# Start-up of the three-layer cross-network kernel: rebalancing of the first block's work across engines, and a new order for step 0

A Trainium2 kernel in raw Bass, reviewed for correctness before it was run.

## The reference

~~~python
import numpy as np
import jax
import jax.numpy as jnp
def _softmax(x, axis=-1):
    return jax.nn.softmax(x, axis=axis)
def _gelu(x):
    return jax.nn.gelu(x, approximate=True)
def _silu(x):
    return jax.nn.silu(x)
def _sigmoid(x):
    return jax.nn.sigmoid(x)
def _layernorm(x, axis=-1, eps=1e-05):
    m = jnp.mean(x, axis=axis, keepdims=True)
    v = jnp.var(x, axis=axis, keepdims=True)
    return (x - m) / jnp.sqrt(v + eps)
def _scatter_add(tgt, idx, src, axis=0):
    return tgt.at[idx].add(src)
def _segment_sum(src, seg, n):
    return jax.ops.segment_sum(src, seg, n)
kernel_name = 'mk_rec_standalone_d1_rec_r8_55eb64'
def setup_inputs(seed: int=0):
    np.random.seed(seed)
    _w = jnp.asarray
    def _rec_inputs():
        import jax
        import jax.numpy as jnp
        _rk = jax.random.key(seed)
        r_x = -0.000849101 + 1.0004 * jax.random.normal(jax.random.fold_in(_rk, 1), (512, 39, 16), jnp.float32)
        return r_x
    r_x = _rec_inputs()
    def _L0_rec_setup():
        import jax, jax.numpy as jnp
        import numpy as np
        LAYER_SIZES = [128, 128, 128]
        F0 = 39
        D = 16
        B = 256
        key = jax.random.key(seed)
        ks = jax.random.split(key, 4)
        field_nums = [F0, LAYER_SIZES[0] // 2, LAYER_SIZES[1] // 2]
        x = jax.random.normal(ks[0], (B, F0, D), dtype=jnp.float32)
        W0 = jax.random.normal(ks[1], (F0 * field_nums[0], LAYER_SIZES[0]), dtype=jnp.float32) * 0.05
        W1 = jax.random.normal(ks[2], (F0 * field_nums[1], LAYER_SIZES[1]), dtype=jnp.float32) * 0.05
        W2 = jax.random.normal(ks[3], (F0 * field_nums[2], LAYER_SIZES[2]), dtype=jnp.float32) * 0.05
        b0 = jnp.zeros((LAYER_SIZES[0],), jnp.float32)
        b1 = jnp.zeros((LAYER_SIZES[1],), jnp.float32)
        b2 = jnp.zeros((LAYER_SIZES[2],), jnp.float32)
        return {'x': x, 'W0': W0, 'W1': W1, 'W2': W2, 'b0': b0, 'b1': b1, 'b2': b2}
    _L0_rec_all = _L0_rec_setup()
    _L0_rec_in = {k: v for k, v in _L0_rec_all.items() if k in ('W0', 'W1', 'W2', 'b0', 'b1', 'b2')}
    del _L0_rec_all
    return {'r_x': r_x, 'L0_rec_W0': _L0_rec_in['W0'], 'L0_rec_W1': _L0_rec_in['W1'], 'L0_rec_W2': _L0_rec_in['W2'], 'L0_rec_b0': _L0_rec_in['b0'], 'L0_rec_b1': _L0_rec_in['b1'], 'L0_rec_b2': _L0_rec_in['b2']}
def reference(r_x, L0_rec_W0, L0_rec_W1, L0_rec_W2, L0_rec_b0, L0_rec_b1, L0_rec_b2):
    import jax
    import jax.numpy as jnp
    def _L0_rec_ref(x, W0, W1, W2, b0, b1, b2):
        import jax, jax.numpy as jnp
        import numpy as np
        LAYER_SIZES = [128, 128, 128]
        F0 = 39
        D = 16
        B = 256
        Ws = [W0, W1, W2]
        bs = [b0, b1, b2]
        h = x
        outs = []
        n_layers = len(LAYER_SIZES)
        for i, S in enumerate(LAYER_SIZES):
            Fk = h.shape[1]
            Wr = Ws[i].reshape(F0, Fk, S)
            out = jax.nn.relu(jnp.einsum('bfd,bgd,fgs->bsd', x, h, Wr) + bs[i][None, :, None])
            if i != n_layers - 1:
                h, direct = (out[:, :S // 2], out[:, S // 2:])
            else:
                direct = out
            outs.append(direct)
        result = jnp.concatenate(outs, axis=1)
        return jnp.sum(result, axis=-1)
    y = _L0_rec_ref(r_x, L0_rec_W0, L0_rec_W1, L0_rec_W2, L0_rec_b0, L0_rec_b1, L0_rec_b2)
    return y
_drawn_inputs = setup_inputs
def setup_inputs(seed=0):
    import zlib
    import numpy as np
    out = dict(_drawn_inputs(seed))
    spreads = {'L0_rec_b0': (0.0, 0.308), 'L0_rec_b1': (0.0, 0.481), 'L0_rec_b2': (0.0, 0.486)}
    factors = {}
    for name, (base, spread) in spreads.items():
        noise = np.random.default_rng([zlib.crc32(name.encode()), seed]).standard_normal(out[name].shape)
        drawn = base * np.exp(spread * noise) if base else spread * noise
        out[name] = jnp.asarray(drawn.astype(out[name].dtype))
    for name, factor in factors.items():
        out[name] = (out[name] * factor).astype(out[name].dtype)
    return out
~~~

## The kernel before

This version passed the check below.

~~~python
from contextlib import ExitStack
import concourse.bass as bass
from concourse import mybir
F32 = mybir.dt.float32
F32R = mybir.dt.float32r
ALU = mybir.AluOpType
ACT = mybir.ActivationFunctionType
AX_X = mybir.AxisListType.X
FIELDS = 39
DIM = 16
BATCH = 512
SIZE = 128
HALF = SIZE // 2
COLS = BATCH * DIM
N = 512
BLOCKS = COLS // N
PAIRS = BLOCKS // 2
LOOP = 4
assert LOOP % 2 == 0 and (BLOCKS - 4) % LOOP == 0
BB = N // DIM
T0 = -(-FIELDS * (FIELDS - 1) // 2 // 128) + 1
LOW_WEIGHTS = 64
SQUARE_FIELD = [*range(FIELDS), *range(LOW_WEIGHTS - FIELDS), *range(FIELDS), *range(LOW_WEIGHTS - FIELDS, FIELDS)]
T12 = -(-FIELDS // 2)
G = 2
TILES = (T0, T12, T12)
KINDS = ("VPWS", "PWPWPPVPPV", "PPWPVPPWPV")
G12 = len(KINDS[1])
SCHEDULE = "111112100122221001212222"
ORDER_0 = "11W 13W 10W 12V 16P 14W 15P 17W 18P 19V 00W 01P 02W 03S"
ORDER_1 = ("22W 27W 20W 21W 10P 11W 23P 12P 13W 24V 14P 25P 00V 01P 02W 15P 03S 16V 17P 18P 19V 26P "
           "28P 29V")
XREP_AT_0, SQUARE_AT_0, SQUARE_LOW_AT_0 = 9, 10, 12
XREP_AT_1, SQUARE_AT_1, SQUARE_LOW_AT_1 = 9, 10, 14
RELU0_AT_1 = 4
SPLIT2_AT_1 = 0
UNDER1_AT, UNDER2_AT = (0, 8), (1, 6)
WHOLE_RING, RAW_RING, HI_RING, LO_RING = 4, 4, 6, 4
V_LAG = 2
WARM = 12
BETWEEN = 10
XREP_AT = 5
SQUARE_AT = 9
SQUARE_LOW_AT = 12
RELU0_AT = 21
RELU1_AT = 0
RELU2_AT = 3
SUM1_AT = 7
SUM2_AT = 8
assert KINDS[1][-1] == KINDS[2][-1] == "V"
def steps(schedule):
    seen, full = [0, 0, 0], []
    for c in schedule:
        layer = int(c)
        full.append((layer, seen[layer], KINDS[layer][seen[layer]]))
        seen[layer] += 1
    assert seen == [len(k) for k in KINDS]
    return full
STEP = steps(SCHEDULE)
BEGIN = {-1: [(0, g, "W") for g in range(len(KINDS[0]))],
         0: [(int(e[0]), int(e[1]), e[2]) for e in ORDER_0.split()],
         1: [(int(e[0]), int(e[1]), e[2]) for e in ORDER_1.split()]}
def order(j):
    if isinstance(j, int):
        return [e for e in BEGIN.get(j, STEP) if 0 <= j + (1, 0, -1)[e[0]] < BLOCKS]
    return STEP
def before(kinds, j, pos):
    here = sum(e[2] in kinds for e in order(j)[:pos])
    if isinstance(j, int):
        return here + sum(e[2] in kinds for i in range(-1, j) for e in order(i))
    return before(kinds, 3, 0) + (j - 3) * sum(e[2] in kinds for e in STEP) + here
def at(j, name):
    return {"xrep": {0: XREP_AT_0, 1: XREP_AT_1}, "square": {0: SQUARE_AT_0, 1: SQUARE_AT_1},
            "square_low": {0: SQUARE_LOW_AT_0, 1: SQUARE_LOW_AT_1}}[name].get(
                j if isinstance(j, int) else 3, {"xrep": XREP_AT, "square": SQUARE_AT, "square_low": SQUARE_LOW_AT}[name])
def first_of(j, layer):
    return next(g for l, g, _ in order(j) if l == layer)
def tiles_of(layer, g):
    return range(G * g, min(G * g + G, TILES[layer]))
def rows_of(layer, t):
    if layer == 0:
        return 128 if t < T0 - 1 else len(SQUARE_FIELD)
    return 128
def row_fields():
    fields = [f for f in range(FIELDS) for _ in range(3)]
    return fields + list(range(128 - len(fields)))
def pair_places():
    fields = row_fields()
    room = [[(p, t) for t in range(T0 - 1) for p in range(128) if fields[p] == f] for f in range(FIELDS)]
    held = [[] for _ in range(FIELDS)]
    def put(pair, tried):
        for f in pair:
            if f not in tried:
                tried.add(f)
                if len(held[f]) < len(room[f]):
                    held[f].append(pair)
                    return True
                for other in list(held[f]):
                    if put(other, tried):
                        held[f].remove(other)
                        held[f].append(pair)
                        return True
        return False
    for a in range(FIELDS):
        for b in range(a + 1, FIELDS):
            assert put((a, b), set())
    return [(p, t, f, pair[0] + pair[1] - f) for f in range(FIELDS) for (p, t), pair in zip(room[f], held[f])]
def weight_places():
    place, n = {}, {"split": 0, "whole": 0}
    for layer, g, kind in sorted(STEP):
        for t in tiles_of(layer, g):
            if kind != "W":
                place[layer, t] = n["split"]
                n["split"] += 1
            elif layer:
                place[layer, t] = n["whole"]
                n["whole"] += 1
            else:
                place[layer, t] = t
    return place, n["split"], n["whole"]
PLACE, N_SPLIT, N_WHOLE = weight_places()
SPLIT_TILES = [[t for l, g, k in sorted(STEP) if l == layer and k != "W" for t in tiles_of(l, g)]
               for layer in range(3)]
SPLIT_FROM = [PLACE[layer, ts[0]] for layer, ts in enumerate(SPLIT_TILES)]
SPLIT_COUNT = [len(ts) for ts in SPLIT_TILES]
SPLIT0 = [(PLACE[0, tiles_of(0, g)[0]], tiles_of(0, g)) for g, k in enumerate(KINDS[0]) if k != "W"]
WHOLE_FROM = [None] + [min(PLACE[layer, t] for g, k in enumerate(KINDS[layer]) if k == "W" for t in tiles_of(layer, g))
                       for layer in (1, 2)]
FOLD = (range(0, G), range(G, 2 * G), range(2 * G, T0))
assert sorted(e[:2] for e in BEGIN[1]) == sorted(e[:2] for e in STEP)
assert sorted(e[:2] for e in BEGIN[0]) == sorted(e[:2] for e in STEP if e[0] < 2)
assert len(SPLIT0) > 0 and SPLIT_COUNT[1] <= 16 and SPLIT_COUNT[2] <= 16
def cin(nc, x, x0, w0a, w0b, w0c, w1, w2, w1_whole, w2_whole, b, out):
    with ExitStack() as ctx:
        def sb(name, shape, dt=F32):
            return ctx.enter_context(nc.sbuf_tensor(name, shape, dt))
        def psum(name, shape):
            return ctx.enter_context(nc.psum_tensor(name, shape, F32))
        def sem(name):
            return ctx.enter_context(nc.semaphore(name))
        w0_tail = sb("w0_tail", [128, T0 - 2 * G, SIZE])
        w_whole = sb("w_whole", [128, N_WHOLE, SIZE])
        w_hi = sb("w_hi", [128, N_SPLIT, SIZE], F32R)
        w_lo = sb("w_lo", [128, N_SPLIT, SIZE], F32R)
        bias = sb("bias", [128, 3])
        xfirst = sb("xfirst", [128, 1 + T0, N])
        xshift = xfirst[:, 1:1 + T0, :]
        xwide = sb("xwide", [128, 2, T12, N])
        z_whole = sb("z_whole", [128, WHOLE_RING, G, N])
        z_raw = sb("z_raw", [128, RAW_RING, G, N])
        z_hi = sb("z_hi", [128, HI_RING, G, N], F32R)
        z_lo = sb("z_lo", [128, LO_RING, G, N], F32R)
        squares = sb("squares", [128, N], F32R)
        direct = sb("direct", [128, 2, N])
        last = sb("last", [128, N])
        sums01 = sb("sums01", [128, BATCH])
        sums2 = sb("sums2", [128, BATCH])
        acc = [psum(f"acc{l}", [128, N]) for l in range(3)]
        h = [psum("h0", [128, N]), psum("h1", [128, N])]
        xrep_psum = psum("xrep_psum", [128, N])
        z_psum = psum("z_psum", [128, G, N])
        stage = [None, xwide[:, 1, T12 - 4:T12, :].rearrange("p a (b s) -> p (a b) s", s=SIZE),
                 xwide[:, 1, T12 - 8:T12 - 4, :].rearrange("p a (b s) -> p (a b) s", s=SIZE)]
        w0_head = sums2[:].rearrange("p (t s) -> p t s", s=SIZE)
        zeros = z_hi[:, HI_RING - 1, 0, :]
        w0_parts = z_raw[:].rearrange("p a g n -> p (a g n)")
        w0_part = [w0_parts[:, 2 * ts[0] * SIZE:2 * (ts[-1] + 1) * SIZE].rearrange("p (e t s) -> p e t s", e=2, s=SIZE)
                   for ts in FOLD]
        w0_in = [sem(f"w0_in{k}") for k in range(len(FOLD))]
        w0_folded = sem("w0_folded")
        w_staged = [None, sem("w1_staged"), sem("w2_staged")]
        w_whole_in = [None, sem("w1_whole_in"), sem("w2_whole_in")]
        w_hi_made = sem("w_hi_made")
        w_lo_made = sem("w_lo_made")
        w0_third_made = sem("w0_third_made")
        w1_lo_made = sem("w1_lo_made")
        w2_lo_made = sem("w2_lo_made")
        bias_in = sem("bias_in")
        xfirst_in = sem("xfirst_in")
        xlast_in = sem("xlast_in")
        xfirst_head_in = [sem("xfirst_head_in0"), sem("xfirst_head_in1")]
        xw_in = [[sem(f"xw_in{p}_{g}") for g in range(G12)] for p in range(2)]
        made = {k: sem(f"z_made_{k}") for k in "WPV"}
        hi_made = sem("hi_made")
        lo_made = {"P": sem("lo_made_P"), "V": sem("lo_made_V")}
        square_x_in = sem("square_x_in")
        square_made = sem("square_made")
        square_lo_made = sem("square_lo_made")
        square_used = sem("square_used")
        whole_used = sem("whole_used")
        split_used = sem("split_used")
        xrep_ready = sem("xrep_ready")
        h_ready = [sem("h0_ready"), sem("h1_ready")]
        acc_read = [sem(f"acc_read{l}") for l in range(3)]
        summed = sem("summed")
        zero_set = sem("zero_set")
        zeros_made = sem("zeros_made")
        out_sent = sem("out_sent")
        def step_of(pair, par):
            return 2 * pair + 1 + par
        def slot(kinds, pair, par, pos, ring):
            j = step_of(pair, par)
            return before(kinds, j if isinstance(j, int) else 3 + par, pos) % ring
        for kinds, ring in (("W", WHOLE_RING), ("P", RAW_RING), ("PV", HI_RING), ("PV", LO_RING)):
            assert LOOP * sum(e[2] in kinds for e in STEP) % ring == 0
        def w0_of(ts):
            first, tensor = (0, w0_head) if ts[-1] < 2 * G else (2 * G, w0_tail)
            return tensor[:, ts[0] - first:ts[-1] + 1 - first, :]
        def has_squares(j):
            return not isinstance(j, int) or (0, len(KINDS[0]) - 1, "S") in order(j)
        def place_of(j, layer):
            return [e[:2] for e in order(j)].index((layer, len(KINDS[layer]) - 1))
        def made_all(j, layer):
            at = max(i for i, e in enumerate(order(j)) if e[0] == layer and e[2] != "S")
            kind = order(j)[at][2]
            return made[kind], before(kind, j, at) + 1
        def ready(eng, semaphore, value):
            if not isinstance(value, int) or value > 0:
                eng.wait_ge(semaphore, value)
        def take(eng, z, hi, lo, layer, g):
            n = len(tiles_of(layer, g))
            return eng.tensor_tensor(lo[:, 0:n, :], z[:, 0:n, :], hi[:, 0:n, :].bitcast(F32), ALU.subtract)
        block = ctx.enter_context(nc.Block())
        @block.sync
        def _(sp):
            def load_first(j, landed, slots=range(1 + T0), tile=xfirst):
                src = bass.AP(x0.tensor, x0.offset + 128 * (1 + T0) * N * j + N * slots[0],
                              [[(1 + T0) * N, 128], [1, len(slots) * N]])
                sp.dma_start(tile[:, slots[0]:slots[-1] + 1, :], src).then_inc(landed, 16)
            def load_wide(j, half, g):
                src = bass.AP(x.tensor, x.offset + 128 * T12 * N * j + 128 * G * N * g, [[G * N, 128], [1, G * N]])
                sp.dma_start(xwide[:, half, G * g:G * (g + 1), :], src).then_inc(xw_in[half][g], 16)
            def refill(pair, par):
                j = step_of(pair, par)
                for pos, (layer, g, kind) in enumerate(order(j)):
                    if layer == 0 and g == len(KINDS[0]) - 1 and not (isinstance(j, int) and j + 2 >= BLOCKS):
                        sp.wait_ge(*made_all(j, 0))
                        load_first(j + 2, xfirst_in, range(0, T0))
                        if kind == "S":
                            sp.wait_ge(square_lo_made, before("S", j, pos) + 1)
                        load_first(j + 2, square_x_in, range(T0, 1 + T0))
                    if layer == 2 and not (isinstance(j, int) and j + 1 >= BLOCKS):
                        sp.wait_ge(made[kind], before(kind, j, pos) + 1)
                        load_wide(j + 1, par, g)
            load_first(0, xfirst_head_in[0], range(0, 1 + G))
            sp.dma_start(w0_part[0], w0a).then_inc(w0_in[0], 16)
            sp.dma_start(w0_part[1], w0b).then_inc(w0_in[1], 16)
            load_first(0, xfirst_head_in[1], range(1 + G, 1 + 2 * G))
            sp.dma_start(w0_part[2], w0c).then_inc(w0_in[2], 16)
            sp.dma_start(bias[:], b).then_inc(bias_in, 16)
            load_first(0, xfirst_in, range(1 + 2 * G, T0))
            load_first(0, xlast_in, range(T0, 1 + T0))
            wide = [g for layer, g, _ in order(0) if layer == 1]
            load_wide(0, 0, wide[0])
            sp.dma_start(w_whole[:, 0:WHOLE_FROM[2], :], w1_whole).then_inc(w_whole_in[1], 16)
            load_wide(0, 0, wide[1])
            sp.dma_start(stage[1][:, 0:SPLIT_COUNT[1], :], w1).then_inc(w_staged[1], 16)
            for g in wide[2:]:
                load_wide(0, 0, g)
            sp.wait_ge(*made_all(-1, 0))
            load_first(1, xfirst_head_in[0], range(0, 1 + G))
            load_first(1, xfirst_head_in[1], range(1 + G, 1 + 2 * G))
            load_first(1, xfirst_in, range(1 + 2 * G, T0))
            load_first(1, square_x_in, range(T0, 1 + T0))
            sp.dma_start(stage[2][:, 0:SPLIT_COUNT[2], :], w2).then_inc(w_staged[2], 16)
            sp.dma_start(w_whole[:, WHOLE_FROM[2]:N_WHOLE, :], w2_whole).then_inc(w_whole_in[2], 16)
            for g in range(G12 - 4):
                load_wide(1, 1, g)
            sp.wait_ge(*made_all(0, 0))
            load_first(2, xfirst_in, range(0, T0))
            sp.wait_ge(w1_lo_made, 2)
            sp.wait_ge(whole_used, before("W", 0, 8))
            for g in range(G12 - 2, G12):
                load_wide(1, 1, g)
            sp.wait_ge(square_lo_made, 1)
            load_first(2, square_x_in, range(T0, 1 + T0))
            sp.wait_ge(w2_lo_made, 2)
            sp.wait_ge(whole_used, before("W", 1, 4))
            for g in range(G12 - 4, G12 - 2):
                load_wide(1, 1, g)
            for par in range(2):
                refill(0, par)
            with sp.Fori(1, PAIRS - 2) as pair:
                for par in range(2):
                    refill(pair, par)
            for par in range(2):
                refill(PAIRS - 2, par)
            done = BATCH - BB
            sp.wait_ge(summed, 2 * BLOCKS - 1)
            sp.dma_start(out[0:HALF, :], sums01[HALF:SIZE, :]).then_inc(out_sent, 16)
            sp.dma_start(out[HALF:SIZE, :], sums01[0:HALF, :]).then_inc(out_sent, 16)
            sp.dma_start(out[SIZE:2 * SIZE, 0:done], sums2[:, 0:done]).then_inc(out_sent, 16)
            sp.wait_ge(summed, 2 * BLOCKS + 1)
            sp.dma_start(out[SIZE:2 * SIZE, done:BATCH], sums2[:, done:BATCH]).then_inc(out_sent, 16)
            sp.wait_ge(out_sent, 64)
        @block.vector
        def _(dve):
            def products(pair, par, pos):
                j = step_of(pair, par)
                layer, g, kind = order(j)[pos]
                if kind == "S":
                    return
                n = len(tiles_of(layer, g))
                rows = rows_of(layer, G * g)
                if layer == 0:
                    if isinstance(j, int) and j == -1:
                        if g < len(xfirst_head_in):
                            dve.wait_ge(xfirst_head_in[g], 16)
                        elif g == len(xfirst_head_in):
                            dve.wait_ge(xfirst_in, 16)
                        else:
                            dve.wait_ge(xlast_in, 16)
                    elif isinstance(j, int) and j == 0:
                        if g == 0:
                            dve.wait_ge(xrep_ready, 1)
                        if g < len(xfirst_head_in):
                            dve.wait_ge(xfirst_head_in[g], 32)
                        else:
                            dve.wait_ge(xfirst_in, 32)
                    elif g == 0:
                        dve.wait_ge(xrep_ready, j + 1)
                        dve.wait_ge(xfirst_in, 16 * (j + 2))
                    if isinstance(j, int) and j < 0:
                        in0 = xfirst[0:rows, 0:1, :].to_broadcast([rows, n, N])
                    else:
                        in0 = xrep_psum[0:rows, None, :].to_broadcast([rows, n, N])
                    in1 = xshift[0:rows, G * g:G * g + n, :]
                    if g == len(KINDS[0]) - 1:
                        in0 = in1
                elif layer == 1:
                    if g == first_of(j, 1):
                        dve.wait_ge(h_ready[0], 2 * (j + 1))
                    dve.wait_ge(xw_in[1 - par % 2][g], 16 * (pair + par // 2 + par % 2 + 1))
                    in0 = h[0][:, None, :].to_broadcast([128, n, N])
                    in1 = xwide[:, 1 - par % 2, G * g:G * g + n, :]
                else:
                    if g == first_of(j, 2):
                        dve.wait_ge(h_ready[1], 2 * j)
                    in0 = h[1][:, None, :].to_broadcast([128, n, N])
                    in1 = xwide[:, par % 2, G * g:G * g + n, :]
                number = before(kind, j, pos)
                if kind == "W":
                    ready(dve, whole_used, number - WHOLE_RING + 1)
                    dst = z_whole[0:rows, slot("W", pair, par, pos, WHOLE_RING), 0:n, :]
                elif kind == "P":
                    ready(dve, lo_made["P"], number - RAW_RING + 1)
                    dst = z_raw[0:rows, slot("P", pair, par, pos, RAW_RING), 0:n, :]
                else:
                    ready(dve, lo_made["V"], number)
                    dst = z_psum[0:rows, 0:n, :]
                nc.vector.tensor_tensor(dst, in0, in1, ALU.mult).then_inc(made[kind], 1)
            def subtract(pair, par, pos):
                j = step_of(pair, par)
                layer, g, _ = order(j)[pos]
                number = before("PV", j, pos)
                dve.wait_ge(hi_made, number + 1)
                ready(dve, split_used, number - LO_RING + 1)
                take(nc.vector, z_psum,
                     z_hi[:, slot("PV", pair, par, pos, HI_RING)],
                     z_lo[:, slot("PV", pair, par, pos, LO_RING)], layer, g).then_inc(lo_made["V"], 1)
            def sum_direct(j, half):
                dve.wait_ge(acc_read[1], j + 1)
                nc.vector.tensor_reduce(sums01[:, bass.ds(BB * j, BB)],
                                        direct[:, half, :].rearrange("p (b d) -> p b d", d=DIM),
                                        AX_X, ALU.add).then_inc(summed, 1)
            def sum_last(j):
                dve.wait_ge(acc_read[2], j + 1)
                nc.vector.tensor_reduce(sums2[:, bass.ds(BB * j, BB)],
                                        last[:].rearrange("p (b d) -> p b d", d=DIM),
                                        AX_X, ALU.add).then_inc(summed, 1)
            def sum_last_half(k):
                dve.wait_ge(acc_read[2], BLOCKS + k)
                first = BB * (BLOCKS - 1) + BB // 2 * k
                nc.vector.tensor_reduce(sums2[:, first:first + BB // 2],
                                        last[:, N // 2 * k:N // 2 * (k + 1)].rearrange("p (b d) -> p b d", d=DIM),
                                        AX_X, ALU.add).then_inc(summed, 1)
            def step(pair, par):
                j = step_of(pair, par)
                late = []
                if (not isinstance(j, int) or j > 1) and order(j - 1)[-1][2] == "V":
                    late.append((V_LAG - 1, *((pair, par - 1) if par else (pair - LOOP // 2, LOOP - 1)), len(order(j - 1)) - 1))
                for pos, (layer, g, kind) in enumerate(order(j)):
                    while late and (kind == "V" or pos > late[0][0]):
                        subtract(*late.pop(0)[1:])
                    if isinstance(j, int) and (j, pos) == UNDER1_AT:
                        split_under(1, w1_lo_made, len(SPLIT0) + 1)
                    if isinstance(j, int) and (j, pos) == UNDER2_AT:
                        split_under(2, w2_lo_made, len(SPLIT0) + 2)
                    if pos == SUM1_AT and not (isinstance(j, int) and j < 1):
                        sum_direct(j - 1, par % 2)
                    if pos == SUM2_AT and not (isinstance(j, int) and j < 2):
                        sum_last(j - 2)
                    products(pair, par, pos)
                    if kind == "V":
                        late.append((pos + (1 if isinstance(j, int) and j == 0 else V_LAG), pair, par, pos))
                kept = order(j)[-1][2] == "V" and not (isinstance(j, int) and j == 0)
                for p in late[:-1] if kept else late:
                    subtract(*p[1:])
            def split_under(layer, made_low, hi_count):
                under, n = slice(HALF, 128), SPLIT_COUNT[layer] - 1
                dve.wait_ge(w_hi_made, hi_count)
                nc.vector.tensor_tensor(w_hi[under, SPLIT_FROM[layer] + n, :], stage[layer][under, n, :],
                                        w_hi[under, SPLIT_FROM[layer] + n, :].bitcast(F32),
                                        ALU.subtract).then_inc(made_low, 1)
            def fold(k):
                ts = FOLD[k]
                dve.wait_ge(w0_in[k], 16)
                nc.vector.tensor_tensor(w0_of(ts), w0_part[k][:, 0], w0_part[k][:, 1], ALU.add).then_inc(w0_folded, 1)
            zero = z_whole[:, WHOLE_RING - 1, 0, :]
            nc.vector.memset(zero, 0.0).then_inc(zero_set, 1)
            dve.wait_ge(zero_set, 1)
            nc.vector.tensor_copy(zeros, zero).then_inc(zeros_made, 1)
            dve.wait_ge(zeros_made, 1)
            products(-1, 0, 0)
            fold(0)
            fold(1)
            products(-1, 0, 1)
            fold(2)
            for pos in range(2, len(order(-1))):
                products(-1, 0, pos)
            a, third = SPLIT0[-1][0], slice(LOW_WEIGHTS, LOW_WEIGHTS + FIELDS)
            dve.wait_ge(w_hi_made, len(SPLIT0))
            nc.vector.tensor_tensor(w_hi[third, a, :], w0_of([T0 - 1])[third, 0, :], w_hi[third, a, :].bitcast(F32),
                                    ALU.subtract).then_inc(w0_third_made, 1)
            step(-1, 1)
            for par in range(2):
                step(0, par)
            with dve.Fori(0, (BLOCKS - 4) // LOOP) as turn:
                for par in range(LOOP):
                    step(LOOP // 2 * turn + 1, par)
            for par in range(2):
                step(PAIRS - 1, par)
            subtract(PAIRS - 1, 1, len(order(BLOCKS)) - 1)
            for k in range(2):
                sum_last_half(k)
        @block.gpsimd
        def _(pool):
            def subtract(pair, par, pos):
                j = step_of(pair, par)
                layer, g, _ = order(j)[pos]
                number = before("PV", j, pos)
                if has_squares(j) and not any(e[2] == "P" for e in order(j)[at(j, "square_low"):pos]) and pos >= at(j, "square_low"):
                    pool.wait_ge(square_lo_made, before("S", j, place_of(j, 0)) + 1)
                pool.wait_ge(hi_made, number + 1)
                ready(pool, split_used, number - LO_RING + 1)
                take(nc.gpsimd, z_raw[:, slot("P", pair, par, pos, RAW_RING)],
                     z_hi[:, slot("PV", pair, par, pos, HI_RING)],
                     z_lo[:, slot("PV", pair, par, pos, LO_RING)], layer, g).then_inc(lo_made["P"], 1)
            def square_low(j):
                n = before("S", j, place_of(j, 0))
                pool.wait_ge(lo_made["P"], before("P", j, at(j, "square_low")))
                pool.wait_ge(square_made, 2 * n + 2)
                nc.gpsimd.tensor_tensor(squares[0:FIELDS, :], xshift[0:FIELDS, T0 - 1, :],
                                        squares[0:FIELDS, :].bitcast(F32), ALU.subtract).then_inc(square_lo_made, 1)
            def step(pair, par):
                j = step_of(pair, par)
                for pos, (layer, g, kind) in enumerate(order(j)):
                    if isinstance(j, int) and j == 1 and pos == SPLIT2_AT_1:
                        split_layer(2, len(SPLIT0) + 2).then_inc(w2_lo_made, 1)
                    if pos == at(j, "square_low") and has_squares(j):
                        square_low(j)
                    if kind == "P":
                        subtract(pair, par, pos)
            def split(raw, a, n, rows, hi_count):
                pool.wait_ge(w_hi_made, hi_count)
                return nc.gpsimd.tensor_tensor(w_lo[0:rows, a:a + n, :], raw, w_hi[0:rows, a:a + n, :].bitcast(F32),
                                               ALU.subtract)
            def split_layer(layer, hi_count):
                n = SPLIT_COUNT[layer] - 1
                return split(stage[layer][:, 0:n, :], SPLIT_FROM[layer], n, 128, hi_count)
            for i, (a, ts) in enumerate(SPLIT0[:-1]):
                split(w0_of(ts), a, len(ts), 128, i + 1).then_inc(w_lo_made, 1)
            split_layer(1, len(SPLIT0) + 1).then_inc(w1_lo_made, 1)
            step(-1, 1)
            for par in range(2):
                step(0, par)
            with pool.Fori(0, (BLOCKS - 4) // LOOP) as turn:
                for par in range(LOOP):
                    step(LOOP // 2 * turn + 1, par)
            for par in range(2):
                step(PAIRS - 1, par)
        @block.tensor
        def _(pe):
            def contract(pair, par, pos):
                j = step_of(pair, par)
                layer, g, kind = order(j)[pos]
                ts = tiles_of(layer, g)
                last_g = g == len(KINDS[layer]) - 1
                first_g = g == first_of(j, layer)
                bank = 0 if isinstance(j, int) and (layer, j) == (2, BLOCKS) else layer
                dst = acc[bank][:, :]
                number = before(kind, j, pos)
                def matmul(w, z, t, first, final):
                    rows = rows_of(layer, t)
                    if w is None:
                        weights = w0_of([t])[0:rows, 0, :]
                    else:
                        weights = w[0:rows, PLACE[layer, t] - (SPLIT_FROM[layer] if w is stage[layer] else 0), :]
                    return nc.tensor.matmul(dst, weights, z[0:rows, t - G * g, :],
                                            start=first and first_g and t == G * g,
                                            stop=final and t == TILES[layer] - 1)
                stacked = ts[-1] if layer and last_g else None
                if first_g:
                    if isinstance(j, int) and (layer, j) == (2, BLOCKS):
                        pe.wait_ge(acc_read[0], BLOCKS)
                    else:
                        ready(pe, acc_read[layer], j + (1, 0, -1)[layer])
                if kind == "W":
                    pe.wait_ge(made["W"], number + 1)
                    z = z_whole[:, slot("W", pair, par, pos, WHOLE_RING)]
                    w = None if layer == 0 else w_whole
                    if layer and isinstance(j, int) and j == layer - 1 and g == first_of(j, layer):
                        pe.wait_ge(w_whole_in[layer], 16)
                    if layer and KINDS[layer][g] != "W":
                        pe.wait_ge(w_staged[layer], 16)
                        w = stage[layer]
                    for t in ts:
                        mm = matmul(w, z, t, True, True)
                    mm.then_inc(whole_used, 1)
                    return
                if isinstance(j, int) and layer == 0 and j in (0, 1):
                    pe.wait_ge(w_lo_made, len(SPLIT0) - 1)
                    pe.wait_ge(w0_third_made, 1)
                if isinstance(j, int) and (layer, j) == (1, 0):
                    pe.wait_ge(w1_lo_made, 2)
                if isinstance(j, int) and (layer, j) == (2, 1):
                    pe.wait_ge(w2_lo_made, 2)
                if kind == "S":
                    pe.wait_ge(square_lo_made, number + 1)
                    matmul(w_hi, squares[:, None, :], ts[0], True, True).then_inc(square_used, 1)
                    return
                pe.wait_ge(hi_made, before("PV", j, pos) + 1)
                hi = z_hi[:, slot("PV", pair, par, pos, HI_RING)]
                for t in ts:
                    matmul(w_hi, hi, t, True, False)
                for t in ts:
                    if t != stacked:
                        matmul(w_lo, hi, t, False, False)
                pe.wait_ge(lo_made[kind], number + 1)
                lo = z_lo[:, slot("PV", pair, par, pos, LO_RING)]
                for t in ts:
                    mm = matmul(w_hi, lo, t, False, True)
                mm.then_inc(split_used, 1)
            def step(pair, par):
                for pos in range(len(order(step_of(pair, par)))):
                    contract(pair, par, pos)
            pe.wait_ge(zeros_made, 1)
            for _ in range(WARM):
                nc.tensor.matmul(acc[2][:, :], zeros[:, 0:SIZE], zeros, start=True, stop=True)
            for pos in range(len(order(-1))):
                if pos < len(FOLD):
                    pe.wait_ge(w0_folded, pos + 1)
                contract(-1, 0, pos)
            for _ in range(BETWEEN):
                nc.tensor.matmul(acc[2][:, :], zeros[:, 0:SIZE], zeros, start=True, stop=True)
            step(-1, 1)
            for par in range(2):
                step(0, par)
            with pe.Fori(0, (BLOCKS - 4) // LOOP) as turn:
                for par in range(LOOP):
                    step(LOOP // 2 * turn + 1, par)
            for par in range(2):
                step(PAIRS - 1, par)
        @block.scalar
        def _(act):
            def high_part(pair, par, pos):
                j = step_of(pair, par)
                layer, g, kind = order(j)[pos]
                n = len(tiles_of(layer, g))
                rows = rows_of(layer, G * g)
                act.wait_ge(made[kind], before(kind, j, pos) + 1)
                ready(act, split_used, before("PV", j, pos) - HI_RING + 1)
                if kind == "P":
                    src = z_raw[0:rows, slot("P", pair, par, pos, RAW_RING), 0:n, :]
                else:
                    src = z_psum[0:rows, 0:n, :]
                nc.scalar.copy(z_hi[0:rows, slot("PV", pair, par, pos, HI_RING), 0:n, :], src).then_inc(hi_made, 1)
            def relu(dst, src, layer, rows):
                return nc.scalar.activation(dst, src, ACT.Relu, bias=bias[rows, layer:layer + 1])
            def wait_acc(layer, j):
                at = place_of(j, layer)
                if order(j)[at][2] == "W":
                    act.wait_ge(whole_used, before("W", j, at) + 1)
                elif order(j)[at][2] == "S":
                    act.wait_ge(square_used, before("S", j, at) + 1)
                else:
                    act.wait_ge(split_used, before("PV", j, at) + 1)
            def copy_xrep(j):
                if isinstance(j, int) and j == 0:
                    act.wait_ge(xfirst_head_in[0], 32)
                else:
                    act.wait_ge(xfirst_in, 16 * (j + 2))
                if not isinstance(j, int) or j > 0:
                    act.wait_ge(*made_all(j - 1, 0))
                nc.scalar.copy(xrep_psum[:], xfirst[:, 0, :]).then_inc(xrep_ready, 1)
            def square(j):
                n, rows = before("S", j, place_of(j, 0)), len(SQUARE_FIELD)
                act.wait_ge(square_x_in, 16 * (n + 1))
                ready(act, square_used, n)
                nc.scalar.activation(squares[0:rows, :], xshift[0:rows, T0 - 1, :], ACT.Square).then_inc(square_made, 1)
            def square_whole(j):
                act.wait_ge(square_made, 2 * before("S", j, place_of(j, 0)) + 1)
                nc.scalar.activation(xshift[0:FIELDS, T0 - 1, :], xshift[0:FIELDS, T0 - 1, :],
                                     ACT.Square).then_inc(square_made, 1)
            def relu0(j, half):
                wait_acc(0, j)
                if not isinstance(j, int) or j >= 0:
                    act.wait_ge(*made_all(j, 1))
                a = acc[0]
                relu(h[0][0:HALF, :], a[0:HALF, :], 0, slice(0, HALF)).then_inc(h_ready[0], 1)
                relu(h[0][HALF:, :], a[0:HALF, :], 0, slice(0, HALF)).then_inc(h_ready[0], 1)
                relu(direct[HALF:, half, :], a[HALF:, :], 0, slice(HALF, SIZE)).then_inc(acc_read[0], 1)
            def relu1(j, half):
                wait_acc(1, j - 1)
                if not isinstance(j, int) or j > 1:
                    act.wait_ge(*made_all(j - 1, 2))
                a = acc[1]
                relu(h[1][0:HALF, :], a[HALF:, :], 1, slice(HALF, SIZE)).then_inc(h_ready[1], 1)
                relu(h[1][HALF:, :], a[HALF:, :], 1, slice(HALF, SIZE)).then_inc(h_ready[1], 1)
                relu(direct[0:HALF, half, :], a[0:HALF, :], 1, slice(0, HALF)).then_inc(acc_read[1], 1)
            def relu2(j):
                wait_acc(2, j - 1)
                relu(last[:], acc[2][:, :], 2, slice(0, SIZE)).then_inc(acc_read[2], 1)
            def relu2_half(k):
                cols = slice(N // 2 * k, N // 2 * (k + 1))
                wait_acc(2, BLOCKS)
                relu(last[:, cols], acc[0][:, cols], 2, slice(0, SIZE)).then_inc(acc_read[2], 1)
            def step(pair, par):
                j = step_of(pair, par)
                def has(low, high):
                    return not isinstance(j, int) or low <= j <= high
                for pos, (layer, g, kind) in enumerate(order(j)):
                    if pos == at(j, "xrep") and has(0, BLOCKS - 2):
                        copy_xrep(j)
                    if pos == at(j, "square") and has(0, BLOCKS - 2):
                        square(j)
                    if pos == at(j, "square") + 1 and has(0, BLOCKS - 2):
                        square_whole(j)
                    if pos == RELU0_AT and has(1, BLOCKS - 2):
                        relu0(j, par % 2)
                    if isinstance(j, int) and (j, pos) == (1, RELU0_AT_1):
                        relu0(0, 1)
                    if isinstance(j, int) and j == 1 and pos == SPLIT2_AT_1:
                        split_layer(2)
                    if pos == RELU1_AT and has(1, BLOCKS):
                        relu1(j, par % 2)
                    if pos == RELU2_AT and has(2, BLOCKS):
                        relu2(j)
                    if kind in "PV":
                        high_part(pair, par, pos)
            def split(raw, a, n, rows):
                nc.scalar.copy(w_hi[0:rows, a:a + n, :], raw).then_inc(w_hi_made, 1)
            def split_layer(layer):
                act.wait_ge(w_staged[layer], 16)
                split(stage[layer][:, 0:SPLIT_COUNT[layer], :], SPLIT_FROM[layer], SPLIT_COUNT[layer], 128)
            act.wait_ge(w0_folded, len(FOLD))
            for a, ts in SPLIT0:
                split(w0_of(ts), a, len(ts), 128)
            act.wait_ge(bias_in, 16)
            relu0(-1, 0)
            split_layer(1)
            step(-1, 1)
            for par in range(2):
                step(0, par)
            with act.Fori(0, (BLOCKS - 4) // LOOP) as turn:
                for par in range(LOOP):
                    step(LOOP // 2 * turn + 1, par)
            for par in range(2):
                step(PAIRS - 1, par)
            for k in range(2):
                relu2_half(k)
def kernel(r_x, L0_rec_W0, L0_rec_W1, L0_rec_W2, L0_rec_b0, L0_rec_b1, L0_rec_b2):
    import numpy as np
    import concourse.bacc as bacc
    from concourse.bass_utils import run_bass_kernel_spmd
    x = np.asarray(r_x).transpose(1, 0, 2).reshape(FIELDS, BLOCKS, N).transpose(1, 0, 2)
    w0 = np.asarray(L0_rec_W0).reshape(FIELDS, FIELDS, SIZE)
    w0a = np.zeros((128, T0, SIZE), np.float32)
    w0b = np.zeros((128, T0, SIZE), np.float32)
    x0 = np.zeros((BLOCKS, 128, 1 + T0, N), np.float32)
    x0[:, :, 0] = x[:, row_fields()]
    for p, t, own, other in pair_places():
        x0[:, p, 1 + t] = x[:, other]
        w0a[p, t] = w0[own, other]
        w0b[p, t] = w0[other, own]
    for p, f in enumerate(SQUARE_FIELD):
        x0[0 if p < FIELDS else 1:, p, T0] = x[0 if p < FIELDS else 1:, f]
        w0a[p, T0 - 1] = w0[f, f]
    pairs = [(t, T12 + t if t < T12 - 1 else t) for t in range(T12)]
    def tiled(w):
        w = w.reshape(FIELDS, HALF, SIZE)
        return w[pairs].reshape(T12, 128, SIZE).transpose(1, 0, 2)
    def some(w, layer, whole):
        return w[:, [t for g, k in enumerate(KINDS[layer]) if (k == "W") == whole for t in tiles_of(layer, g)]]
    def swapped(w):
        return np.concatenate([w[..., HALF:], w[..., :HALF]], axis=-1)
    w1 = tiled(swapped(np.asarray(L0_rec_W1)))
    w2 = tiled(np.asarray(L0_rec_W2))
    arrays = {
        "x": np.repeat(x[:, pairs].reshape(BLOCKS, G12, G, 2, N).transpose(0, 1, 3, 2, 4), HALF, axis=2),
        "x0": x0,
        **{name: np.stack([w0a[:, ts[0]:ts[-1] + 1], w0b[:, ts[0]:ts[-1] + 1]], axis=1)
           for name, ts in zip(("w0a", "w0b", "w0c"), FOLD)},
        "w1": some(w1, 1, False),
        "w2": some(w2, 2, False),
        "w1_whole": some(w1, 1, True),
        "w2_whole": some(w2, 2, True),
        "b": np.stack([np.asarray(L0_rec_b0), swapped(np.asarray(L0_rec_b1)), np.asarray(L0_rec_b2)], axis=1),
    }
    arrays = {k: np.ascontiguousarray(v) for k, v in arrays.items()}
    nc = bacc.Bacc("TRN2", target_bir_lowering=False, num_devices=1,
                   dynamic_dma_scratch_size=1024)
    args = [nc.dram_tensor(k, v.shape, F32, kind="ExternalInput").ap() for k, v in arrays.items()]
    out = nc.dram_tensor("out", (2 * SIZE, BATCH), F32, kind="ExternalOutput").ap()
    cin(nc, *args, out)
    r = run_bass_kernel_spmd(nc, [arrays], core_ids=[0])
    return np.ascontiguousarray(r.results[0]["out"].T)
~~~

## The change

The change shortens the start of the pipeline, before the steady loop. The Vector engine produces the second copy of layer 0's first ReLU result, so ScalarE can start splitting layer 1's weights earlier. The small in-place weight correction for layer 1 moves from the Vector engine to GpSimd. In step 0, group 18 of layer 1 becomes a whole fp32 product and 17 moves ahead of 15, which leaves GpSimd and ScalarE fewer split groups; one filler matmul is dropped.

~~~diff
--- before.py
+++ after.py
@@ -26,20 +26,20 @@
 TILES = (T0, T12, T12)
 KINDS = ("VPWS", "PWPWPPVPPV", "PPWPVPPWPV")
 G12 = len(KINDS[1])
 SCHEDULE = "111112100122221001212222"
-ORDER_0 = "11W 13W 10W 12V 16P 14W 15P 17W 18P 19V 00W 01P 02W 03S"
+ORDER_0 = "11W 13W 10W 12V 16P 14W 17W 15P 18W 19V 00W 01P 02W 03S"
 ORDER_1 = ("22W 27W 20W 21W 10P 11W 23P 12P 13W 24V 14P 25P 00V 01P 02W 15P 03S 16V 17P 18P 19V 26P "
            "28P 29V")
 XREP_AT_0, SQUARE_AT_0, SQUARE_LOW_AT_0 = 9, 10, 12
 XREP_AT_1, SQUARE_AT_1, SQUARE_LOW_AT_1 = 9, 10, 14
 RELU0_AT_1 = 4
 SPLIT2_AT_1 = 0
-UNDER1_AT, UNDER2_AT = (0, 8), (1, 6)
+UNDER2_AT = (1, 6)
 WHOLE_RING, RAW_RING, HI_RING, LO_RING = 4, 4, 6, 4
 V_LAG = 2
 WARM = 12
-BETWEEN = 10
+BETWEEN = 9
 XREP_AT = 5
 SQUARE_AT = 9
 SQUARE_LOW_AT = 12
 RELU0_AT = 21
@@ -381,10 +381,8 @@
                     late.append((V_LAG - 1, *((pair, par - 1) if par else (pair - LOOP // 2, LOOP - 1)), len(order(j - 1)) - 1))
                 for pos, (layer, g, kind) in enumerate(order(j)):
                     while late and (kind == "V" or pos > late[0][0]):
                         subtract(*late.pop(0)[1:])
-                    if isinstance(j, int) and (j, pos) == UNDER1_AT:
-                        split_under(1, w1_lo_made, len(SPLIT0) + 1)
                     if isinstance(j, int) and (j, pos) == UNDER2_AT:
                         split_under(2, w2_lo_made, len(SPLIT0) + 2)
                     if pos == SUM1_AT and not (isinstance(j, int) and j < 1):
                         sum_direct(j - 1, par % 2)
@@ -421,8 +419,12 @@
             a, third = SPLIT0[-1][0], slice(LOW_WEIGHTS, LOW_WEIGHTS + FIELDS)
             dve.wait_ge(w_hi_made, len(SPLIT0))
             nc.vector.tensor_tensor(w_hi[third, a, :], w0_of([T0 - 1])[third, 0, :], w_hi[third, a, :].bitcast(F32),
                                     ALU.subtract).then_inc(w0_third_made, 1)
+            dve.wait_ge(bias_in, 16)
+            dve.wait_ge(whole_used, len(order(-1)))
+            nc.vector.tensor_scalar(h[0][HALF:, :], acc[0][0:HALF, :], bias[0:HALF, 0:1], 0.0, ALU.add,
+                                    ALU.max).then_inc(h_ready[0], 1)
             step(-1, 1)
             for par in range(2):
                 step(0, par)
             with dve.Fori(0, (BLOCKS - 4) // LOOP) as turn:
@@ -469,8 +471,12 @@
                 n = SPLIT_COUNT[layer] - 1
                 return split(stage[layer][:, 0:n, :], SPLIT_FROM[layer], n, 128, hi_count)
             for i, (a, ts) in enumerate(SPLIT0[:-1]):
                 split(w0_of(ts), a, len(ts), 128, i + 1).then_inc(w_lo_made, 1)
+            n = SPLIT_COUNT[1] - 1
+            pool.wait_ge(w_hi_made, len(SPLIT0) + 1)
+            nc.gpsimd.tensor_tensor(w_hi[HALF:, SPLIT_FROM[1] + n, :], stage[1][HALF:, n, :],
+                                    w_hi[HALF:, SPLIT_FROM[1] + n, :].bitcast(F32), ALU.subtract).then_inc(w1_lo_made, 1)
             split_layer(1, len(SPLIT0) + 1).then_inc(w1_lo_made, 1)
             step(-1, 1)
             for par in range(2):
                 step(0, par)
@@ -607,9 +613,12 @@
                 if not isinstance(j, int) or j >= 0:
                     act.wait_ge(*made_all(j, 1))
                 a = acc[0]
                 relu(h[0][0:HALF, :], a[0:HALF, :], 0, slice(0, HALF)).then_inc(h_ready[0], 1)
-                relu(h[0][HALF:, :], a[0:HALF, :], 0, slice(0, HALF)).then_inc(h_ready[0], 1)
+                if isinstance(j, int) and j < 0:
+                    split_layer(1)
+                else:
+                    relu(h[0][HALF:, :], a[0:HALF, :], 0, slice(0, HALF)).then_inc(h_ready[0], 1)
                 relu(direct[HALF:, half, :], a[HALF:, :], 0, slice(HALF, SIZE)).then_inc(acc_read[0], 1)
             def relu1(j, half):
                 wait_acc(1, j - 1)
                 if not isinstance(j, int) or j > 1:
@@ -657,9 +666,8 @@
             for a, ts in SPLIT0:
                 split(w0_of(ts), a, len(ts), 128)
             act.wait_ge(bias_in, 16)
             relu0(-1, 0)
-            split_layer(1)
             step(-1, 1)
             for par in range(2):
                 step(0, par)
             with act.Fori(0, (BLOCKS - 4) // LOOP) as turn:
~~~

## The check

The check is the build for the chip, then a run in the instruction-level simulator with its race detector on. The run must end, and the outputs must be finite and agree with the reference within bounds. The ways it can end:

A. it passes
B. a data race: two accesses to the same memory (SBUF, PSUM or DRAM) that nothing orders, a PSUM bank conflict among them
C. a semaphore race: a wait that different increments can meet, or an increment or clear that is not ordered with a wait and can change what the wait sees
D. deadlock or hang: instructions wait on each other for ever, whether the build finds the cycle, the simulator stops, or the run times out
E. NaN or inf turns up in an output or on the way
F. wrong values: finite, but they differ from the reference by more than the check allows
G. a read of memory that was never written or still holds another tile's data, or an access out of bounds
H. the build refuses the kernel: no space, an operand or instruction that the hardware rules do not allow, or a check of the builder such as low-precision accumulation
I. the chip stops the program with an error

## The review, before the run

**Staged layer 1 weights against the refill of `xwide` (least trust).** `stage[1]` is `xwide[:, 1, T12 - 4:T12, :]`, which is slots 16 to 19 of half 1. PE reads it for every W group of step 0 whose steady kind is not W: `if layer and KINDS[layer][g] != "W": ... w = stage[layer]`.

- With `KINDS[1] = "PWPWPPVPPV"`, the old order had three such groups: 10W, 14W and 17W. The new order adds 18W, because `KINDS[1][8]` is P.
- SP overwrites those slots with `load_wide(1, 1, g)` for g = 8 and 9. The guards are `made_all(0, 0)`, `w1_lo_made >= 2` and `sp.wait_ge(whole_used, before("W", 0, 8))`. This last line is unchanged and holds a literal position.
- W numbers now run 0–3 for step -1, then 11W=4, 13W=5, 10W=6, 14W=7, 17W=8, 18W=9, 00W=10, 02W=11.
- Position 8 is now 18W itself, so `before("W", 0, 8)` = 4 + 5 = 9. That covers 17W only; 18W finishes at `whole_used` = 10.
- In the old order position 8 was 18P and the last staged W group was 17W, so 9 was exactly enough.

The other guards do not close the gap.

- `made_all(0, 0)` is `made["W"] >= 12`. Product 11 waits only for `whole_used >= 11 - 4 + 1 = 8`.
- The V and P groups before it wait on `lo_made` and `hi_made`. Their PV numbers are below 5, so the `split_used` waits are empty and none of them reaches PE.
- `w1_lo_made` comes from GpSimd.

The bytes do overlap. Tiles 16 and 17 sit at stage places 12 and 13, in slot 19, and `load_wide(1, 1, 9)` writes slots 18 and 19. The DMA write and PE's weight read for 18W are unordered.

**`acc[0]`, first block.** ACT's `relu(h[0][0:HALF, :], a[0:HALF, :], ...)` and the new DVE `tensor_scalar(h[0][HALF:, :], acc[0][0:HALF, :], ...)` both start at `whole_used >= 4`. Both read partitions 0–63 of the same bank, and nothing orders them. The Trainium skill's PSUM page counts two engines reading one bank and quadrant at once as a collision. The writes to `h[0]` go to different quadrants, which that page allows. This is a second suspect of the same kind; whether the detector reports two reads is less certain.

**PE overwriting `acc[0]` after DVE's read.** `acc_read[0]` counts only ACT. However, DVE's 11W product waits for `h_ready[0] >= 2`, which includes its own `tensor_scalar`. PE's 00W waits for a later `made["W"]`. This is ordered.

**`h_ready[0]`.** ACT adds one and DVE adds one, and the wait is 2. The next increments come after `made_all(0, 1)`. Safe.

**`w1_lo_made`.** Two GpSimd increments replace one from DVE and one from GpSimd. PE and SP wait for 2. GpSimd waits for `w_hi_made >= 4`, which ACT's `split_layer(1)` supplies inside `relu0(-1, 0)`. The corrected last tile and the `n` tiles of `split_layer` are disjoint. Safe.

**Deadlock.** DVE's new wait needs four W groups by PE. Those need only the zeros, products and folds already issued; DVE's wait on `bias_in` needs only the bias DMA. There is no cycle.

**Rings.** Step 0 now has 8 W and 5 PV groups. Slots use absolute counts, and the LOOP divisibility asserts depend on STEP, which is unchanged. `zeros` in z_hi slot 5 is first overwritten by 10P of step 1. By then ACT's `relu1` has waited for 19V's `split_used`, so the BETWEEN matmuls are done.

**Positions 9, 10 and 12 of step 0.** xrep, square and square_low still fall where they did. `before("P", 0, 12)` is 3 and those three groups precede it.

**Numerics and operands.** Add bias then max with 0 equals the ReLU. The output is fp32 in PSUM, with one PSUM tensor input and a `[64, 1]` SBUF scalar. Treating 18W as whole fp32 is at least as accurate as splitting it. Dropping one filler matmul changes no value.

A 3%, B 90%, C 1%, D 1%, E 0.5%, F 2%, G 0.5%, H 1%, I 1%

Forecast: B

## The result

The version failed with a data race.

~~~text
PsumBankConflict: PSUM bank conflict (core 0): Activation READ(acc0) and the earlier DVE READ(acc0) both use PSUM bank 0, partitions 0-31, and nothing orders them: the earlier instruction is DVE instruction #11 and engine Activation is only synchronized with DVE instructions through #9. Two engines may not access one 2048-byte PSUM bank within the same 32-partition quadrant at the same time, reads included and whether or not their bytes overlap (here partitions 0-63 on DVE and 0-63 on Activation): the bank is one single-ported RAM per partition and the hardware does not arbitrate. On trn2 the NEFF runs to completion and NRT reports TRAINIUM_NC_ERROR_TYPE_PSUM_COLLISION (NRT_EXEC_COMPLETED_WITH_ERR, code 1004), a colliding read can return corrupted data and a colliding Activation or DVE write is mostly dropped; measured for every pairing of a PE write, an Activation read or write and a DVE read or write in one block, clean across quadrants and across banks. Order the two with a semaphore wait, or put them on different banks. (neuron-cc's scheduler fences such pairs, in a pass concourse does not run; Tile serializes the accesses to each PSUM bank.)
Prior Instruction I-435 : DVE TensorScalarPtr wait:S[whole_used]>=4 out=[dt.float32@h0_set+32768:[[512, 64], [1, 512]]] in=[dt.float32@acc0_set:[[512, 64], [1, 512]], dt.float32@bias_set:[[3, 64], [1, 1]], 0] op0=AluOpType.add reverse0=False op1=AluOpType.max reverse1=False apply_transpose=False is_tensor_scalar_addr=False is_scalar_tensor_tensor=False is_tensor_tensor_scan=False negate_second_output=False  update:S[h0_ready]++1
Current Instruction I-3673 : ACT Activation wait:S[whole_used]>=4 out=[dt.float32@h0_set:[[512, 64], [1, 512]]] in=[dt.float32@acc0_set:[[512, 64], [1, 512]], dt.float32@bias_set:[[3, 64], [1, 1]], 1, 0] func=ActivationFunctionType.Relu  update:S[h0_ready]++1
~~~

## The repair

A later version passed the same check. Against the failing version:

~~~diff
--- before.py
+++ after.py
@@ -38,7 +38,7 @@
 WHOLE_RING, RAW_RING, HI_RING, LO_RING = 4, 4, 6, 4
 V_LAG = 2
 WARM = 12
-BETWEEN = 9
+BETWEEN = 10
 XREP_AT = 5
 SQUARE_AT = 9
 SQUARE_LOW_AT = 12
@@ -269,7 +269,7 @@
             sp.wait_ge(*made_all(0, 0))
             load_first(2, xfirst_in, range(0, T0))
             sp.wait_ge(w1_lo_made, 2)
-            sp.wait_ge(whole_used, before("W", 0, 8))
+            sp.wait_ge(whole_used, before("W", 0, 9))
             for g in range(G12 - 2, G12):
                 load_wide(1, 1, g)
             sp.wait_ge(square_lo_made, 1)
@@ -420,10 +420,6 @@
             dve.wait_ge(w_hi_made, len(SPLIT0))
             nc.vector.tensor_tensor(w_hi[third, a, :], w0_of([T0 - 1])[third, 0, :], w_hi[third, a, :].bitcast(F32),
                                     ALU.subtract).then_inc(w0_third_made, 1)
-            dve.wait_ge(bias_in, 16)
-            dve.wait_ge(whole_used, len(order(-1)))
-            nc.vector.tensor_scalar(h[0][HALF:, :], acc[0][0:HALF, :], bias[0:HALF, 0:1], 0.0, ALU.add,
-                                    ALU.max).then_inc(h_ready[0], 1)
             step(-1, 1)
             for par in range(2):
                 step(0, par)
@@ -474,8 +470,10 @@
                 split(w0_of(ts), a, len(ts), 128, i + 1).then_inc(w_lo_made, 1)
             n = SPLIT_COUNT[1] - 1
             pool.wait_ge(w_hi_made, len(SPLIT0) + 1)
+            pool.wait_ge(w_lo_made, len(SPLIT0) - 1)
             nc.gpsimd.tensor_tensor(w_hi[HALF:, SPLIT_FROM[1] + n, :], stage[1][HALF:, n, :],
                                     w_hi[HALF:, SPLIT_FROM[1] + n, :].bitcast(F32), ALU.subtract).then_inc(w1_lo_made, 1)
+            pool.wait_ge(w1_lo_made, 1)
             split_layer(1, len(SPLIT0) + 1).then_inc(w1_lo_made, 1)
             step(-1, 1)
             for par in range(2):
@@ -614,10 +612,9 @@
                     act.wait_ge(*made_all(j, 1))
                 a = acc[0]
                 relu(h[0][0:HALF, :], a[0:HALF, :], 0, slice(0, HALF)).then_inc(h_ready[0], 1)
+                relu(h[0][HALF:, :], a[0:HALF, :], 0, slice(0, HALF)).then_inc(h_ready[0], 1)
                 if isinstance(j, int) and j < 0:
                     split_layer(1)
-                else:
-                    relu(h[0][HALF:, :], a[0:HALF, :], 0, slice(0, HALF)).then_inc(h_ready[0], 1)
                 relu(direct[HALF:, half, :], a[HALF:, :], 0, slice(HALF, SIZE)).then_inc(acc_read[0], 1)
             def relu1(j, half):
                 wait_acc(1, j - 1)
~~~

## Which parts matter

Each of these was run through the same check:

- the repair without its part at lines 41 to 41 (from `BETWEEN = 9`) of the failing version: passed the check
- only the part of the repair at lines 423 to 426 (from `dve.wait_ge(bias_in, 16)`) of the failing version: failed with a data race ("RaceCondition: Serialization hazard (Pool instruction with Q7 core 4 reading SBUF partitions 64-79 then Pool instruction with Q7 core 0 reading SBUF partitions 64-79): the earlier instruction is Pool instruction #7 and engine Pool is only synchronized with Pool instructions through #4 when the current instruction issues; two Q7 cores both reading, or both writing, the same 16 SBUF partitions at the same time can corrupt data and hang the Pool engine (seen on trn2 hardware). Make the Pool engine wait for the earlier instruction's completion before it issu")
- the repair without its part at lines 272 to 272 (from `sp.wait_ge(whole_used, before("W", 0, 8))`) of the failing version: failed with a data race ("RaceCondition: Single-core race (core 0) / WRITE(xwide) without proper synchronization with prior op READ(xwide) which is PE instruction #58, but this WRITE is only synchronized with PE instructions through #51. The current op is SDMA packets on HWDGE queue of SP (qSPDynamicHW) engines 0,1,2,3,4,5,6,7,8,9,10,11,12,13,14,15 (#34 on engine 0). / Prior Instruction I-2069 :  PE Matmult wait:S[w1_staged]>=16 out=[dt.float32@acc1_set:[[512, 128], [1, 512]]] in=[dt.float32@z_whole_set+1024:[[4096, 128], [1, 512]], dt.float32@xwide_set+19968:[[20480, 128], [1, 1")
- the repair without its part at lines 477 to 479 (from `nc.gpsimd.tensor_tensor(w_hi[HALF:, SPLIT_FROM[1] + n, :], stage[1][HA`) of the failing version: failed with a data race ("RaceCondition: Serialization hazard (Pool instruction with Q7 core 4 reading SBUF partitions 64-79 then Pool instruction with Q7 core 0 reading SBUF partitions 64-79): the earlier instruction is Pool instruction #7 and engine Pool is only synchronized with Pool instructions through #4 when the current instruction issues; two Q7 cores both reading, or both writing, the same 16 SBUF partitions at the same time can corrupt data and hang the Pool engine (seen on trn2 hardware). Make the Pool engine wait for the earlier instruction's completion before it issu")
- the repair without its part at lines 617 to 620 (from `if isinstance(j, int) and j < 0:`) of the failing version: deadlocked ("DeadlockException: Deadlock detected! / simulate(): machine quiescent with 19 timeline(s) still parked — deadlock: /   core 0 I-1446: parked on SemWait { wait: SyncWait { sync_type: semaphore, id: 141, ant_name: Some("hi_made"), wait_mode: sem_ge_imm, wait_value: Some(2), wait_reg: None }, receive_overhead_ns: 35 }")
- only the part of the repair at lines 41 to 41 (from `BETWEEN = 9`) of the failing version: failed with a data race, as before

## Why

**The reported fault.** The change has the Vector engine make the second copy of layer 0's first ReLU result: `nc.vector.tensor_scalar(h[0][HALF:, :], acc[0][0:HALF, :], bias[0:HALF, 0:1], 0.0, ALU.add,`. ScalarE makes the first copy in `relu0(-1, 0)`: `relu(h[0][0:HALF, :], a[0:HALF, :], 0, slice(0, HALF))`. Both read partitions 0–63 of `acc[0]`, and both start on `whole_used` reaching 4. Neither waits for the other.

The tool's numbers can be counted out. The Vector engine's instructions are:
- memset (#1) and tensor_copy (#2);
- the first product (#3), `fold(0)` (#4) and `fold(1)` (#5);
- the second product (#6) and `fold(2)` (#7);
- the third and fourth products (#8, #9);
- the `w_hi[third]` subtract (#10);
- the new `tensor_scalar` (#11).

The fourth increment of `whole_used` follows a matmul that waited for `made["W"] >= 4`, which is product #9. ScalarE is therefore ordered behind #9 and not behind #11, as the message says.

**What cures it.** Deleting lines 423 to 426 removes the Vector engine's read. That part alone no longer gives the PSUM message; its run stops at the third hazard below. By the code it would not be enough in any case, because `h_ready[0]` then gets one increment where the Vector engine's 11W waits for 2.

The part at 617 to 620 restores `relu(h[0][HALF:, :], ...)` for every `j`, and without it the kernel deadlocked. In code order the Vector engine waits at 11W, the first entry of step 0. The next `h_ready[0]` increments are in ScalarE's `relu0(0, 1)` in step 1. They come after ScalarE's step 0 high parts, which wait for products that the Vector engine has not reached. With both parts in place, one engine makes both reads. This is a cure, not a silencing.

**A second race.** `sp.wait_ge(whole_used, before("W", 0, 8))` was left as it was when step 0 was reordered. It yields 4 + 5 = 9, which covers 17W but not 18W, now at position 8.

With `BETWEEN = 10`, PE's matmuls count as 12 + 7 + 10 = 29. Then 11W, 13W and 10W reach 35, 12V and 16P reach 47, 14W 49, 17W 51, and 15P 57. So 18W is #58 and #59. The run without this part reports #58 read and order only through #51.

The offset 19968 is half 1 (10240) plus slot 16 (8192) plus 12 × 128, that is stage place 12, tile 16. It lies in slot 19, which `load_wide(1, 1, 9)` overwrites. `before("W", 0, 9)` gives 10 and cures it.

**A third hazard.** The layer 1 correction moved to GpSimd starts at partition `HALF`, among Pool instructions that start at partition 0. At that point nothing made Pool wait for its own earlier work. Without the waits at 477 to 479 the check reports two Q7 cores reading partitions 64–79. The repair waits for the two layer 0 splits before the correction (`w_lo_made`) and for the correction before `split_layer` (`w1_lo_made`).

**Why the PSUM message comes first.** The correction waits for `w_hi_made >= 4`. ScalarE gives that only after its first ReLU, so the bank conflict is met earlier. The `xwide` refill is later still.

**No part in it.** `BETWEEN` has nothing to do with any of this: the repair without it passed.

**Not settled.** The evidence does not say which two Pool instructions clash. Pool's #7 cannot be counted from the code shown. Core 4 followed by core 0 would suit a 128-partition split followed by the correction, if core 0 takes the first 16 partitions of an operand; that is an inference. Whether each of the two Pool waits is needed alone was not run. Ordering the two PSUM reads with a semaphore instead of deleting one was not run.

## On a chip

The PSUM conflict could do harm when the two reads overlap, and both are released by the same semaphore value. The Trainium skill's PSUM page reports ScalarE reads against VectorE reads on one bank and quadrant raising `PSUM_COLLISION` with mostly wrong data for the readers. No run on a chip is shown for this kernel; harm from the `xwide` race would depend on timing, and for the Pool hazard only the tool message speaks of hardware.

## The review in hindsight

The forecast of B was right, and both races the review named were real. It put most weight on `before("W", 0, 8)`. Its arithmetic (9 covers 17W, 18W is 10, slot 19 overwritten) agrees exactly with the run that leaves that part out.

The reported conflict was its second suspect: "nothing orders them" is the deciding step. It then hedged with "whether the detector reports two reads is less certain". The page it had just cited includes reads against reads, so that suspect deserved equal rank. The `acc[0]` reads also come earlier in the start-up than the refill, which the code shows.

It missed the third hazard. "The corrected last tile and the `n` tiles of `split_layer` are disjoint. Safe." assumed that disjoint bytes are enough for consecutive Pool instructions. The new instruction starts at partition 64 beside ones starting at 0, with no semaphore between them. That was visible in the diff. The pages do say that Pool instructions in sequence are no barrier between cores, but they give the rule for reads after writes. The read-against-read rule appears only in the tool message.

One small slip: "PV numbers are below 5, so the `split_used` waits are empty" fails for 01P, number 4, whose subtract waits for `split_used >= 1`. That covers only 12V, so the conclusion stands.

## What to carry to other kernels

When work on a PSUM tile is shared out to a second engine, check the two engines' reads against each other by bank and quadrant, not only reads against writes: a common start semaphore orders neither. When an order string is permuted, re-evaluate every literal position that indexes it, such as `before("W", 0, 8)`, and check that the count still covers the last reader. When an instruction moves to GpSimd with a start partition other than its neighbours', check what makes Pool wait for completion between it and the Pool instructions around it. One reported race can stand in front of others, so do not stop at the first.
